# A change to a kernel

A Trainium2 kernel in raw Bass. Each change is traced through the code before it is run; then its result is given, and at the end why.

## The inputs

From the reference program:

~~~python
kernel_name = 'mk_vit_tower_d2_tok_img768_r4_0a89f5'
~~~

The reference program's inputs, by name, type and shape:

~~~text
x: float32 [8, 64, 112, 112]
L0_tok_W: float32 [192, 576]
L0_tok_b: float32 [192]
L0_attn_W_qkv: float32 [192, 576]
L0_attn_W_proj: float32 [192, 192]
L0_attn_b_proj: float32 [192]
L0_attn_temp: float32 [8, 1, 1]
L0_ffn_fc1_w: float32 [768, 192]
L0_ffn_fc1_b: float32 [768]
L0_ffn_fc2_w: float32 [192, 768]
L0_ffn_fc2_b: float32 [192]
L0_ffn_gate_pair: float32 [6, 2, 192]
L0_ffn_atom_in_w: float32 [5, 768, 192]
L0_ffn_atom_in_b: float32 [5, 768]
L0_ffn_atom_out_w: float32 [5, 192, 768]
L0_ffn_atom_out_b: float32 [5, 192]
L0_ffn_balance_bias: float32 [6, 2]
L1_attn_Wq: float32 [192, 192]
L1_attn_Wk: float32 [192, 192]
L1_attn_Wv: float32 [192, 192]
L1_attn_Wu: float32 [192, 192]
L1_attn_Wg: float32 [36, 192]
L1_attn_Wo: float32 [192, 192]
L1_attn_prior_mu: float32 [1, 1, 12, 16]
L1_attn_prior_log_tau: float32 [1, 1, 12, 1]
L1_ffn_ln_w: float32 [192]
L1_ffn_w_router: float32 [192, 16]
L1_ffn_wi: float32 [16, 192, 768]
L1_ffn_wo: float32 [16, 768, 192]
~~~

## The kernel

This version passes the check below. Parts that the changes do not touch are left out, as marked.

~~~python
from contextlib import ExitStack
import numpy as np
import concourse.bass as bass
from concourse import mybir
ALU = mybir.AluOpType
ACT = mybir.ActivationFunctionType
AX = mybir.AxisListType
F32 = mybir.dt.float32
U32 = mybir.dt.uint32
B, CIN, IMG = 8, 64, 112
D = 192
DH = D // 2
OUTW = IMG // 2
T = 2 * OUTW
L = OUTW * OUTW
NC = L // T
NQ = NC // 4
# ... lines 18 to 26 left out
E, CAP = 16, 64
EP = 32
RN, SD, MEAN, PROB = D, D + 1, D + 2, D + 3
ROW = D + 4
TPASS = 4
FAR = float(1 << 20)
NEG = -1.0e30
STAGE_COLUMNS = 10624
# ... lines 35 to 40 stand in the diff
    "mixing": "gram gk prodk prodq t1sb mix att0 norm0",
    "hidden": "hid",
# ... lines 43 to 70 left out
        self.sem, self.names, self.at = sem, names.split(), 0
    def mark(self, instruction, name):
        assert self.names[self.at % len(self.names)] == name, (name, self.names, self.at)
        instruction.then_inc(self.sem, 1)
        self.at += 1
    def value(self, done, name):
        return done * len(self.names) + self.names.index(name) + 1
def build_tower(nc, xin, packed, out, rows, wi, wo_e, nb=B):
    where, total = pack_columns()
    ctx = ExitStack()
    with ctx:
# ... lines 82 to 86 left out
        PS = ctx.enter_context(nc.psum_tensor("PS", [128, 8, 512], F32))
# ... lines 88 to 90 left out
        def bank(k, p, n):
            return PS[0:p, k, 0:n]
# ... lines 93 to 98 left out
        halves = {n: w(n).rearrange("p (k n) -> p k n", k=2)
                  for n in ("wq0", "wk0", "wvT", "wproj", "fc1", "wqkv", "wug", "wo", "router", "atom_in")}
        fc2 = w("fc2").rearrange("p (k n) -> p k n", k=FT)
        ident, tri, ones, zeros = w("ident"), w("tri"), w("ones"), w("zeros")
        cos = w("cos").rearrange("p (c d) -> p c d", d=HD // 2)
        sin = w("sin").rearrange("p (c d) -> p c d", d=HD // 2)
        eps_ln, eps_rms = w("eps")[:, 0:1], w("eps")[:, 1:2]
        U = sb("U", [128, STAGE_COLUMNS])
# ... lines 107 to 119 left out
        hx = h[:, :, 0:D]
        hold_c = sb("hc", [128, NC * D])
        hc = hold_c[0:T, :].rearrange("p (c n) -> p c n", c=NC)
        xs = sb("xs", [128, 2, PLANES, SLAB * OUTW])
        xg = sb("xg", [T, 4, D])
        xh = sb("xh", [T, 4, D])
        xT = sb("xT", [DH, 2, 4, T])
# ... lines 127 to 130 left out
        mv = [sb(f"mv{n}", [T, NC, 2]) for n in range(4)]
        rs = [sb(f"rs{n}", [T, NC]) for n in range(4)]
# ... lines 133 to 188 left out
        qT = stage("qT", [128, 3, 3, T])
        kT = stage("kT", [128, 3, T])
# ... lines 191 to 196 stand in the diff
        prio = stage("prio", [T, E, NC])
        rtmp = stage("rtmp", [T, E, NC])
# ... lines 199 to 201 left out
        rn = sb("rn", [T, NC])
# ... lines 203 to 225 left out
        S = {n: sem(n) for n in (
            "held packed_in atoms_in piece_in x_in0 x_in1 leads_given slots_kept "
            "conv_done conv_out xg_ready gram_read xh_ready turned xt_ready mix_done bias_in att_rsum h1_ready "
            "fc1_done gelu_done patches_done h2_ready ug_done ug_out gates_kept before_kept us_done uprod_done s_kept "
            "qk_done v_done rope_done qk_ready v_out squared rn_ready c_ready v3_ready kt_done qt_done kt_out qt_out "
            "s_done s_out st_done st_out o_done o_out osum_ready osq_out ovar osd_out oln_ready "
# ... lines 232 to 255 left out
        dT = Steps(sem("vector_stats4"), "stat agg keep")
# ... lines 257 to 259 left out
        dI = Steps(sem("vector_rms"), "mean sq ms rn keep")
        dQ = Steps(sem("vector_rstd4"), "one_sd rstd")
        aQ = Steps(sem("scalar_sd4"), "sd")
        aI = Steps(sem("scalar_rms"), "rms")
# ... lines 264 to 272 left out
        def ch(t, i, c, n=1):
            return t[:, bass.ds(4 * i + c, n)]
        def one(ap):
            return ap.rearrange("p a n -> p (a n)")
# ... lines 277 to 281 left out
        def hold(eng):
            eng.sem_inc(S["held"], 1)
# ... lines 284 to 359 left out
        def _(pe):
# ... lines 361 to 423 left out
            def chain_mirror(b):
                pe.wait_ge(dB.sem, dB.value(b, "g1"))
                pB.mark(tr(bank(2, DH, DH), gram[:, 0, DH:D], ident[0:DH, 0:DH]), "mirror")
            def chain_products(b):
                pe.wait_ge(dB.sem, dB.value(b, "g2"))
                for bk, name in ((4, "wk0"), (5, "wq0")):
                    for n in range(2):
                        for k in range(2):
                            m = mm(PS[0:DH, bk, n * D:(n + 1) * D], gram[:, k, n * DH:(n + 1) * DH],
                                   halves[name][:, k, :], start=k == 0, stop=k == 1)
                pB.mark(m, "gw")
            def chain_logits(b):
                pe.wait_ge(dB.sem, dB.value(b, "pq"))
                for n in range(2):
                    for k in range(2):
                        mm(PS[0:DH, 2, n * DH:(n + 1) * DH], halves["wq0"][:, k, n * DH:(n + 1) * DH],
                           gk[:, k, n * DH:(n + 1) * DH], start=k == 0, stop=k == 1)
                for k in range(2):
                    mm(bank(3, DH, D), ones[0:DH, 0:DH], prodk[:, k, :], start=k == 0, stop=k == 1)
                for n in range(2):
                    for k in range(2):
                        m = mm(PS[0:DH, 3, D + n:D + n + 1], prodq[:, k, n * DH:(n + 1) * DH], ones[0:DH, 0:1],
                               start=k == 0, stop=k == 1)
                pB.mark(m, "qk")
# ... lines 448 to 453 left out
            def chain_mixing(b):
                pe.wait_ge(dB.sem, dB.value(b, "t1"))
                for n in range(2):
                    for k in range(2):
# ... lines 458 to 463 stand in the diff
                    chain_products(b)
                    chain_logits(b)
# ... lines 466 to 469 left out
                def stage_c(i, more):
                    q = b * (TPASS * NQ) + i
                    g = b * NQ + i
                    for p in range(2):
                        pe.wait_ge(S["xt_ready"], 2 * q + p + 3)
                        pe.wait_ge(S["h1_ready"], 2 * g + p + 1)
                        tile_pair(p, 6 + p, xT, mix, D).then_inc(S["mix_done"], 1)
                        if more:
                            turn(q + 1, p)
                def route_sums():
                    pe.wait_ge(dR.sem, dR.value(after, "onehot"))
                    flat = onehot[:, :, :].rearrange("p e c -> p (e c)")
                    mm(bank(2, T, E * NC), tri, flat, start=True, stop=True)
# ... lines 483 to 494 stand in the diff
                    hold(pe)
                    for k in range(2):
                        m = tr(PS[0:DH, 5, k * NCLS:(k + 1) * NCLS], xc[:, k * DH:(k + 1) * DH],
# ... lines 498 to 615 left out
            def back(b, more):
# ... lines 617 to 648 left out
                def turn_part(c, n, bk):
                    for k in range(3):
                        t = tr(PS[:, bk, k * T:(k + 1) * T],
                               qk[:, c, n * HL + 4 * k:n * HL + 4 * k + 4, :].rearrange("p h d -> p (h d)"),
# ... lines 653 to 673 stand in the diff
                    if c == 0:
                        pe.wait_ge(S["v_out"], 2 * g + 1)
# ... lines 676 to 680 left out
                def turn_queries(i, c, routed=False):
                    g = b * NQ + i
                    if c and routed:
                        pe.wait_ge(S["rt_xt"], 2 * (g - 2) + c - 1)
# ... lines 685 to 688 left out
                def turn_outputs(i, p, last=False):
                    g = b * NQ + i
                    pe.wait_ge(S["oln_ready"], 2 * g + p + 1)
                    if p:
                        pe.wait_ge(S["ot_out"], 2 * g + 1)
                    else:
                        pe.wait_ge(*((S["o_out"], 4 * g + 5) if last else (S["qt_out"], 4 * g + 5)))
                    for j in range(2):
                        for k in range(2):
                            m = tr(PS[0:DH, 1, (2 * k + j) * T:(2 * k + j + 1) * T],
                                   osum[:, 2 * p + j, k * DH:(k + 1) * DH], ident[0:T, 0:T])
                    m.then_inc(S["ot_done"], 1)
                def project_outputs(i, p, last=False):
                    g = b * NQ + i
                    pe.wait_ge(S["ot_out"], 2 * g + p + 1)
                    if not last and p == 0:
                        pe.wait_ge(S["v_out"], 2 * g + 4)
                    tile_pair(p, p, oT, halves["wo"], D).then_inc(S["wo_done"], 1)
# ... lines 707 to 721 left out
                def new_state(i, c):
                    g = b * NQ + i
                    pe.wait_ge(S["v3_ready"], 4 * g + c + 5)
                    pe.wait_ge(S["st_out"], 4 * g + c + 1)
                    for k in range(3):
                        for j in range(4):
                            m = mm(PS[32 * j:32 * j + 32, 7, k * 3 * HD:(k + 1) * 3 * HD],
                                   qk[:, c, HL + 4 * k + j, :],
                                   v3[:, c, 4 * k + j, :, :].rearrange("p j d -> p (j d)"),
                                   start=False, stop=False, skip_group_check=True)
                    m.then_inc(S["st_done"], 1)
# ... lines 733 to 752 left out
                def outputs(i, c):
                    g = b * NQ + i
                    for j in range(4):
                        pe.wait_ge(S["s_out"], 16 * g + 4 * c + j + 1)
                        for k in range(3):
                            n = 4 * k + j
                            for at in range(0, T, 32):
                                to = min(at + 32, T)
# ... lines 761 to 769 left out
                def stage_h(i, first=False, last=False, routed=False):
# ... lines 771 to 787 left out
                    for c in range(1, 4):
# ... lines 789 to 794 left out
                        else:
                            if not last:
                                pe.wait_ge(S["qt_out"], 4 * (b * NQ + i) + 4)
                                if routed:
                                    pe.wait_ge(S["lg_out"], b * NQ + i)
                                turn_pair(i + 1, 0)
# ... lines 801 to 807 stand in the diff
                    outputs(i, 3)
# ... lines 809 to 811 left out
                stage_h(1)
# ... lines 813 to 840 stand in the diff
            with pe.Fori(0, nb - 1) as b:
# ... lines 842 to 847 stand in the diff
            pR.mark(mm(bank(3, T, E * NC), ones[0:T, 0:T], flat, start=True, stop=True), "sums")
            with pe.Fori(0, NQ) as i:
                fill(nb - 1, i)
# ... lines 851 to 889 left out
        def _(act):
            A = nc.scalar.activation
# ... lines 892 to 898 left out
            def pair_out(q, p, bk):
                act.wait_ge(S["turned"], 2 * q + p + 3)
                A(xT[:, :, 2 * p:2 * p + 2, :], bank(bk, DH, 4 * T).rearrange("p (k c t) -> p k c t", k=2, c=2),
                  ACT.Copy).then_inc(S["xt_ready"], 1)
# ... lines 903 to 905 left out
            def residual(b, i):
                for p in range(2):
                    act.wait_ge(S["res_ready"], 2 * (b * NQ + i) + p + 1)
                    for c in (2 * p, 2 * p + 1):
                        row = one(ch(h, i, c))
                        m = A(hs[:, c, :], row[:, 0:D], ACT.Identity, scale=row[:, SD:SD + 1],
                              bias=row[:, MEAN:MEAN + 1])
                    m.then_inc(S["xs_ready"], 1)
            def conv_deviation(b, i):
# ... lines 915 to 920 stand in the diff
            def chain_exp(b):
# ... lines 922 to 925 left out
            def route_exp(b):
                act.wait_ge(dR.sem, dR.value(b, "shift"))
                aR.mark(A(rtmp[:, :, :], rtmp[:, :, :], ACT.Exp), "exp")
            def front(b, after=None):
# ... lines 930 to 932 left out
                def first_normal(i, p):
# ... lines 934 to 936 left out
                    for c in (2 * p, 2 * p + 1):
                        m = A(xh[:, c, :], one(ch(hc, i, c)), ACT.Identity, scale=ch(rs[0], i, c),
                              bias=ch(nbias0, i, c))
# ... lines 940 to 947 stand in the diff
                def mixed(i):
# ... lines 949 to 959 stand in the diff
                act.wait_ge(dC.sem, dC.value(b * NQ, "keep"))
                deviations(1, aR2, slice(0, 4), "sd0")
                xt_out(b * (TPASS * NQ) + NQ)
                act.wait_ge(dC.sem, dC.value(b * NQ + NQ - 1, "keep"))
                deviations(1, aR2, slice(4, NC), "sd")
                def gelus(i):
                    g = b * NQ + i
                    act.wait_ge(S["patches_done"], 2 * g + 2)
                    for f in range(FT):
                        act.wait_ge(S["fc1_done"], FT * g + f + 1)
                        A(hid[:, f, :, :].rearrange("p c t -> p (c t)"), PS[:, 2 + f % 4, 0:4 * T], ACT.Gelu,
                          bias=w("fc1_b")[:, f:f + 1]).then_inc(S["gelu_done"], 1)
# ... lines 972 to 1002 left out
                act.wait_ge(dD.sem, dD.value(b * NQ + NQ - 1, "keep"))
                deviations(2, aR3, slice(4, NC), "sd")
                def ug_to_sbuf(i, more):
# ... lines 1006 to 1009 left out
                    for p in range(2):
                        act.wait_ge(S["ug_done"], 2 * g + p + 1)
                        A(ug[:, 2 * p:2 * p + 2, :], bank(2 + p, T, 2 * GU).rearrange("p (c n) -> p c n", c=2),
                          ACT.Copy).then_inc(S["ug_out"], 1)
# ... lines 1014 to 1020 left out
                aG.mark(A(gates[:, :, :], gates[:, :, :], ACT.Sigmoid), "gates")
                aG.mark(A(state[:, 0, :, :, :], spread(zeros[:, 0:9 * HD].rearrange("p (k d) -> p k d", k=3), 2, 4),
                          ACT.Copy),
# ... lines 1024 to 1046 stand in the diff
                        act.wait_ge(S["rt_turned"], 2 * (b * NQ + behind) + 2)
                        act.wait_ge(S["x_kept"], b * NQ + behind + 2)
                        hold(act)
                    for p in range(2):
                        act.wait_ge(S["turned"], 2 * q + p + 1)
                        hold(act)
                        for c in (2 * p, 2 * p + 1):
                            m = A(xh[:, c, :], one(ch(hx, i, c)), ACT.Identity, scale=ch(rs[2], i, c),
                                  bias=ch(nbias, i, c))
                        m.then_inc(S["xh_ready"], 1)
                def v_out(i, p):
                    g = b * NQ + i
                    act.wait_ge(S["v3_ready"], 4 * g + 4)
                    act.wait_ge(S["v_done"], 2 * g + p + 1)
                    A(vs[:, 2 * p:2 * p + 2, :], bank((6, 0)[p], T, 2 * D).rearrange("p (c n) -> p c n", c=2),
                      ACT.Copy).then_inc(S["v_out"], 1)
                def square(i, c):
                    g = b * NQ + i
                    act.wait_ge(S["qk_ready"], 4 * g + c + 5)
                    A(rope1[:, c, :, :], qk[:, c, :, 0:HD], ACT.Square).then_inc(S["squared"], 1)
                def roots(i, p):
                    act.wait_ge(dH.sem, dH.value(b * NQ + i, f"ss{p}"))
                    A(nrm[:, 2 * p:2 * p + 2, :], nrm[:, 2 * p:2 * p + 2, :], ACT.Sqrt).then_inc(S["rn_ready"], 1)
# ... lines 1070 to 1077 left out
                def state_out(i, c):
                    act.wait_ge(S["st_done"], 4 * (b * NQ + i) + c + 5)
                    for j in range(4):
                        lanes = slice(32 * j, 32 * j + 32)
                        m = A(state[lanes, (c + 1) % 2, :, j, :],
                              PS[lanes, 7, 0:9 * HD].rearrange("p (k d) -> p k d", k=3), ACT.Copy)
                    m.then_inc(S["st_out"], 1)
# ... lines 1085 to 1091 left out
                def outputs_turned(i, p, bk):
                    act.wait_ge(S["ot_done"], 2 * (b * NQ + i) + p + 1)
                    A(oT[:, :, 2 * p:2 * p + 2, :], bank(bk, DH, 4 * T).rearrange("p (k c t) -> p k c t", k=2, c=2),
                      ACT.Copy).then_inc(S["ot_out"], 1)
                def stage_h(i, first=False, last=False, routed=False):
# ... lines 1097 to 1134 left out
                    state_out(i, 2)
                    if routed:
# ... lines 1137 to 1147 stand in the diff
                normal(0)
                for p in range(2):
                    pair_out(b * (TPASS * NQ) + 3 * NQ, p, 6)
                stage_h(0, first=True)
                stage_h(1)
# ... lines 1153 to 1177 stand in the diff
            with act.Fori(0, nb - 1) as b:
# ... lines 1179 to 1184 stand in the diff
            def rows_turned(e):
                act.wait_ge(S["moe_turned"], e + 1)
# ... lines 1187 to 1190 left out
            def hidden(e):
                act.wait_ge(S["moe_o"], 2 * e + 3)
                for f in (0, 2, 4):
                    act.wait_ge(S["moe_f"], 6 * e + f + 7)
                    A(mh[:, f, :], PS[:, 2 + f % 4, :], ACT.Relu).then_inc(S["moe_ra"], 1)
# ... lines 1196 to 1201 left out
        def _(dve):
            tt, ts, stt = nc.vector.tensor_tensor, nc.vector.tensor_scalar, nc.vector.scalar_tensor_tensor
            red, cp = nc.vector.tensor_reduce, nc.vector.tensor_copy
            def settle(steps, done, name):
                dve.wait_ge(steps.sem, steps.value(done, name))
# ... lines 1207 to 1293 left out
            def conv_normal(b, i):
                g = b * NQ + i
                dve.wait_ge(aA.sem, aA.value(g, "sd"))
# ... lines 1297 to 1314 left out
                    conv_normal(0, i)
            def chain_gram(b):
# ... lines 1317 to 1325 stand in the diff
                dB.mark(tt(prodk[:, :, :], gw[0], halves["wk0"], ALU.mult), "pk")
                dB.mark(tt(prodq[:, :, :], gw[1], halves["wq0"], ALU.mult), "pq")
            def chain_logits(b):
# ... lines 1329 to 1340 left out
            def chain_softmax(b):
# ... lines 1342 to 1344 left out
                nc.vector.reciprocal(rsum[:, :], rsum[:, :]).then_inc(S["att_rsum"], 1)
                dve.wait_ge(S["att_rsum"], b + 1)
                dB.mark(tt(att0[:, :, :], att0[:, :, :], spread(rsum[:, :], 2, DH), ALU.mult), "att")
            def chain_projected(b):
                dve.wait_ge(pB.sem, pB.value(b, "t1"))
                dB.mark(cp(t1sb[:, :, :], bank(2, DH, 2 * D).rearrange("p (k n) -> p k n", k=2)), "t1")
# ... lines 1351 to 1356 stand in the diff
                dR.mark(tt(lg[:, :, :], lg[:, :, :], spread(rn[:, :], 1, E), ALU.mult), "scale")
                settle(dR, b, "scale")
# ... lines 1359 to 1369 left out
            def route_prob(b):
                dve.wait_ge(aR.sem, aR.value(b, "exp"))
                dR.mark(red(prob[:, :], rtmp[:, :, :].rearrange("p e c -> p c e"), AX.X, ALU.add), "psum")
                settle(dR, b, "psum")
                dR.mark(nc.vector.reciprocal(prob[:, :], prob[:, :]), "prob")
                settle(dR, b, "prob")
                dR.mark(tt(prs[:, :], prob[:, :], rn[:, :], ALU.mult), "prs")
                dR.mark(cp(h[:, :, PROB], prob[:, :]), "keepp")
            def route_order(b):
                dve.wait_ge(pR.sem, pR.value(b, "sums"))
                flat = [t[:, :, :].rearrange("p e c -> p (e c)") for t in (prio, rtmp, onehot)]
                dR.mark(nc.vector.tensor_tensor_scan(flat[0], w("reset")[:, 0:E * NC], bank(3, T, E * NC), 0.0,
                                                     ALU.mult, ALU.add), "scan")
                settle(dR, b, "scan")
                dR.mark(tt(flat[0], flat[0], bank(3, T, E * NC), ALU.subtract), "excl")
                settle(dR, b, "excl")
                dR.mark(tt(flat[0], flat[0], bank(2, T, E * NC), ALU.add), "prio")
            def route_places(b):
# ... lines 1388 to 1397 left out
                dR.mark(ts(posx[:, :], posx[:, :], w("poff")[:, bass.ds(b, 1)], None, ALU.add), "posx")
                settle(dR, b, "posx")
# ... lines 1400 to 1412 stand in the diff
                        dve.wait_ge(S["bias_in"], 2 * NQ * b + i + 1)
                        dve.wait_ge(S["mix_done"], 2 * g + p + 3)
                        add_pair(i, p, 6 + p, x=hc, to=hc).then_inc(S["h1_ready"], 1)
                    prepare_next()
                    dve.wait_ge(S["h1_ready"], 2 * g + 4)
                    stats(dC, g, i, 1, x=hc)
# ... lines 1419 to 1421 left out
                def first_normal():
                    dve.wait_ge(S["h1_ready"], 2 * NQ * b + 2 * NQ + 2)
                    dve.wait_ge(aR2.sem, aR2.value(b, "sd0"))
                    dR2.mark(nc.vector.reciprocal(rs[1][:, 0:4], rs[1][:, 0:4]), "rstd0")
                    settle(dR2, b, "rstd0")
                    dE.mark(cp(cres[:, :], h_class), "h")
# ... lines 1428 to 1442 stand in the diff
                def patches(b, after):
                    def next_quad(i):
                        normalise(b * (TPASS * NQ) + NQ + i + 1, i + 1, 1, x=hc)
                    def fed(i, amid=lambda: None, more_picks=True):
# ... lines 1447 to 1450 left out
                        for p in range(2):
                            dve.wait_ge(S["bias_in"], 2 * NQ * b + NQ + i + 1)
                            dve.wait_ge(S["patches_done"], 2 * g + p + 3)
                            add_pair(i, p, 6 + p, x=hc).then_inc(S["h2_ready"], 1)
# ... lines 1455 to 1461 left out
                    if after is not None:
                        route_places(after)
                        dve.wait_ge(S["x_kept"], NQ * after + NQ + 1)
# ... lines 1465 to 1546 left out
                    dve.wait_ge(aR3.sem, aR3.value(b, "sd"))
# ... lines 1548 to 1571 left out
            def back(b, more):
# ... lines 1573 to 1668 left out
                def deviation(i, p):
                    pair = slice(2 * p, 2 * p + 2)
                    dve.wait_ge(S["osd_out"], 2 * (b * NQ + i) + p + 1)
                    dL.mark(nc.vector.reciprocal(ost[:, pair, :], ost[:, pair, :]), f"rec{p}")
                def projected(i, p):
                    g = b * NQ + i
# ... lines 1675 to 1697 stand in the diff
                    stats(dT, g, i, 3)
                def stage_h(i, first=False, last=False, behind=False):
                    if behind:
                        dve.wait_ge(S["turned"], 2 * (b * (TPASS * NQ) + 3 * NQ + i) + 4)
# ... lines 1702 to 1728 left out
                    weigh(i, 1, last)
                    masked(i, 3)
# ... lines 1731 to 1785 stand in the diff
            route_places(nb - 1)
            dve.wait_ge(S["x_kept"], NQ * nb + 1)
            with dve.Fori(0, NQ) as i:
                picks(nb - 1, i)
                unrouted(nb - 1, i)
                dve.wait_ge(S["slots_done"], 4 * (NQ * (nb - 1) + i) + 8)
                slots_sum(nb - 1)
            dve.wait_ge(S["slots_kept"], NQ * nb + 1)
# ... lines 1794 to 1799 left out
            cp(sidx[:, :, :], empty[:, :, :].rearrange("p b e -> p e b")).then_inc(S["index_ready"], 1)
# ... lines 1801 to 1836 left out
        def _(pool):
            tt, ts, cp = nc.gpsimd.tensor_tensor, nc.gpsimd.tensor_scalar, nc.gpsimd.tensor_copy
            pool.wait_ge(S["packed_in"], 16)
            give_leads(pool, gates_kept=1, v3_ready=4, qk_ready=4, slots_done=4)
            def add_bias(b, i, ready, name, x):
                pool.wait_ge(S["xh_ready"], ready)
                tt(ch(x, i, 0, 4), ch(x, i, 0, 4), spread(w(name), 1, 4), ALU.add).then_inc(S["bias_in"], 1)
            def scaled(b, i):
                for p in range(2):
                    pool.wait_ge(S["res_ready"], 2 * (b * NQ + i) + p + 1)
                    tt(xo[:, 2 * p:2 * p + 2, :], ch(hx, i, 2 * p, 2), spread(w("lnw")[0:T], 1, 2), ALU.mult)\
                        .then_inc(S["xo_ready"], 1)
            def image(b, after=None):
                if after is not None:
                    pool.wait_ge(S["x_kept"], NQ * after + NQ + 1)
                    hold(pool)
                with pool.Fori(0, NQ) as i:
                    add_bias(b, i, 2 * (b * (TPASS * NQ) + i) + 2, "bproj", hc)
                with pool.Fori(0, NQ) as i:
                    if after is not None:
                        scaled(after, i)
                    add_bias(b, i, 2 * (b * (TPASS * NQ) + NQ + i) + 2, "fc2_b", hc)
# ... lines 1859 to 1863 left out
                cp(usum[0:1, 0, :], taumu[0:1]).then_inc(S["before_kept"], 1)
                with pool.Fori(0, NQ) as i:
# ... lines 1866 to 1873 left out
                    cp(ch(gates, i, 0, 4), ug[:, :, D:GU]).then_inc(S["gates_kept"], 1)
                def rotated(i, c):
                    g = b * NQ + i
                    pool.wait_ge(S["rope_done"], 4 * g + c + 1)
                    pool.wait_ge(S["st_done"], 4 * g + c + 1)
# ... lines 1879 to 1944 left out
            image(0)
            with pool.Fori(1, nb) as b:
                image(b, after=b - 1)
            pool.wait_ge(S["x_kept"], NQ * nb + 1)
            with pool.Fori(0, NQ) as i:
                scaled(nb - 1, i)
            pool.wait_ge(S["index_ready"], 1)
            pool.wait_ge(S["rows_written"], 16 * NQ * nb + 16)
            pool.wait_ge(S["out_written"], 16 * NQ * nb + 16)
            def gather(e, s, n, first=False):
                if not first:
                    pool.wait_ge(S["moe_y"], 2 * e)
                cp(gi[s][:, :], gidx[:, bass.ds(e, 1), :].rearrange("p a b -> p (a b)")).then_inc(S["gi_ready"], 1)
# ... lines 1958 to 1963 left out
            def scatter(e, k2, s, first=False):
                if not first:
                    pool.wait_ge(S[f"scattered{s}"], 64 * k2)
                cp(si[s][:, :], sidx[:, bass.ds(e, 1), :].rearrange("p a b -> p (a b)")).then_inc(S["si_ready"], 1)
# ... lines 1968 to 2038 left out
        "router": _ktiles(np.pad(a["L1_ffn_w_router"], ((0, 0), (0, EP - E))), DH),
# ... lines 2040 to 2077 left out
~~~

## The check

Each version is built for the chip and then run in the instruction-level simulator with its race detector on. The run must end, and the outputs must be finite and agree with the reference within bounds. A version can fail by a data race, a semaphore race, a deadlock, NaN or inf, wrong values, a read of memory that it has not written, or a refusal by the build. The simulator fills memory that was never written with NaN and refuses most reads of bytes that still belong to an earlier tile.

## Change 1, to the kernel above

~~~diff
--- before.py
+++ after.py
@@ -35,6 +35,7 @@
 STARTS = {"class": 2692, "sums": 2692, "route": 2692, "kept": 5228, "logits": 10176}
 PIECE = 15
 PIECE_AT = 7728
+XR_AT = 6528
 GRAM_AT = 144
 GROUPS = {
     "attend": "att o3 vs osum v3 qT kT",
@@ -191,6 +192,7 @@
         state = sb("state", [128, 2, 3, 4, 3 * HD])
         ost = sb("ost", [T, 4, HL])
         oT = xT
+        xR = U[0:DH, XR_AT:XR_AT + 2 * 4 * T].rearrange("p (k c t) -> p k c t", k=2, c=4)
         osq = U[0:T, o3_at + 3 * HL * 3 * HD:o3_at + 3 * HL * 3 * HD + 2 * D].rearrange("p (c n) -> p c n", c=2)
         lg = stage("lg", [T, E, NC])
         onehot = stage("onehot", [T, E, NC])
@@ -458,6 +460,25 @@
                         m = mm(PS[0:DH, 3, n * D:(n + 1) * D], halves["wvT"][:, k, n * DH:(n + 1) * DH],
                                t1sb[:, k, :], start=k == 0, stop=k == 1)
                 pB.mark(m, "mix")
+            def router_turn(b, n, p, bk, x):
+                pe.wait_ge(S["rt_xh"], 2 * (b * NQ + n) + p + 1)
+                for j in range(2):
+                    for k in range(2):
+                        t = tr(PS[0:DH, bk, (2 * k + j) * T:(2 * k + j + 1) * T],
+                               x[:, 2 * p + j, k * DH:(k + 1) * DH], ident[0:T, 0:T])
+                t.then_inc(S["rt_turned"], 1)
+            def router_logits(b, n, bk, x):
+                pe.wait_ge(S["rt_xt"], 2 * (b * NQ + n) + 2)
+                for c in range(4):
+                    for k in range(2):
+                        m = mm(PS[0:T, bk, 4 * T + c * E:4 * T + (c + 1) * E], x[:, k, c, :], halves["router"][:, k, 0:E],
+                               start=k == 0, stop=k == 1)
+                m.then_inc(S["lg_done"], 1)
+            def last_turned(b):
+                for p in range(2):
+                    router_turn(b, NQ - 1, p, 4 + p, xg)
+            def last_logits(b):
+                router_logits(b, NQ - 1, 4, xR)
             def front(b, after=None):
                 if after is None:
                     chain_mirror(b)
@@ -483,12 +504,14 @@
                     pR.mark(mm(bank(3, T, E * NC), ones[0:T, 0:T], flat, start=True, stop=True), "sums")
                 for p in range(2):
                     turn(b * (TPASS * NQ), p)
-                stage_c(0, True)
-                if after is not None:
-                    route_sums()
-                with pe.Fori(1, NQ - 1) as i:
-                    stage_c(i, True)
-                stage_c(NQ - 1, False)
+                for i in range(NQ):
+                    stage_c(i, i < NQ - 1)
+                    if after is not None and i == 1:
+                        last_turned(after)
+                    if after is not None and i == 2:
+                        last_logits(after)
+                    if after is not None and i == 4:
+                        route_sums()
                 def class_turned():
                     pe.wait_ge(dE.sem, dE.value(b, "xc"))
                     pe.wait_ge(S["gelu_done"], FT * NQ * b + 4)
@@ -653,21 +676,9 @@
                                ident[0:T, 0:T])
                     return t
                 def turn_routed(n, p):
-                    g = b * NQ + n
-                    pe.wait_ge(S["rt_xh"], 2 * g + p + 1)
-                    for j in range(2):
-                        for k in range(2):
-                            t = tr(PS[0:DH, 6, (2 * k + j) * T:(2 * k + j + 1) * T],
-                                   xh[:, 2 * p + j, k * DH:(k + 1) * DH], ident[0:T, 0:T])
-                    t.then_inc(S["rt_turned"], 1)
-                def logits(n):
-                    g = b * NQ + n
-                    pe.wait_ge(S["rt_xt"], 2 * g + 2)
-                    for c in range(4):
-                        for k in range(2):
-                            m = mm(PS[0:T, 6, 4 * T + c * E:4 * T + (c + 1) * E], xT[:, k, c, :], halves["router"][:, k, 0:E],
-                                   start=k == 0, stop=k == 1)
-                    m.then_inc(S["lg_done"], 1)
+                    router_turn(b, n, p, 6, xh)
+                def logits(n, x=xT):
+                    router_logits(b, n, 6, x)
                 def turn_keys(i, c):
                     g = b * NQ + i
                     pe.wait_ge(S["qk_ready"], 4 * g + c + 5)
@@ -801,7 +812,10 @@
                             if more:
                                 gram_behind(i)
                         outputs(i, c - 1)
-                        new_state(i, c)
+                        if last and c == 3:
+                            pe.sem_inc(S["st_done"], 1)
+                        else:
+                            new_state(i, c)
                     if not last:
                         turn_pair(i + 1, 1)
                     carried(i, 3, last)
@@ -813,28 +827,23 @@
                 with pe.Fori(2, NQ - 1) as i:
                     stage_h(i, routed=True)
                 stage_h(NQ - 1, last=True, routed=True)
+                if more:
+                    chain_mirror(b + 1)
                 pe.wait_ge(S["lg_out"], b * NQ + NQ - 1)
                 turn_routed(NQ - 2, 0)
+                if more:
+                    chain_products(b + 1)
                 pe.wait_ge(S["rt_xt"], 2 * (b * NQ + NQ - 2) + 1)
                 turn_routed(NQ - 2, 1)
-                logits(NQ - 2)
                 turn_outputs(NQ - 1, 0, last=True)
-                if more:
-                    chain_mirror(b + 1)
-                    chain_products(b + 1)
-                turn_outputs(NQ - 1, 1, last=True)
-                project_outputs(NQ - 1, 0, last=True)
+                logits(NQ - 2, xR)
                 if more:
                     chain_logits(b + 1)
+                project_outputs(NQ - 1, 0, last=True)
+                turn_outputs(NQ - 1, 1, last=True)
                 project_outputs(NQ - 1, 1, last=True)
-                pe.wait_ge(S["lg_out"], b * NQ + NQ)
-                turn_routed(NQ - 1, 0)
-                pe.wait_ge(S["rt_xt"], 2 * (b * NQ + NQ - 1) + 1)
-                turn_routed(NQ - 1, 1)
                 if more:
                     chain_projected(b + 1)
-                logits(NQ - 1)
-                if more:
                     chain_mixing(b + 1)
             conv_stage()
             front(0)
@@ -842,6 +851,8 @@
                 back(b, more=True)
                 front(b + 1, after=b)
             back(nb - 1, more=False)
+            last_turned(nb - 1)
+            last_logits(nb - 1)
             pe.wait_ge(dR.sem, dR.value(nb - 1, "onehot"))
             flat = onehot[:, :, :].rearrange("p e c -> p (e c)")
             mm(bank(2, T, E * NC), tri, flat, start=True, stop=True)
@@ -915,6 +926,32 @@
                 act.wait_ge(dA.sem, dA.value(b * NQ + i, "keep"))
                 hold(act)
                 aA.mark(A(ch(rs[0], i, 0, 4), ch(mv[0], i, 0, 4)[:, :, 1], ACT.Sqrt, bias=eps_ln[0:T]), "sd")
+            def router_deviation(b, n):
+                act.wait_ge(dT.sem, dT.value(b * NQ + n, "keep"))
+                hold(act)
+                aQ.mark(A(ch(rs[3], n, 0, 4), ch(mv[3], n, 0, 4)[:, :, 1], ACT.Sqrt, bias=eps_ln[0:T]), "sd")
+            def router_rows(b, n, x):
+                act.wait_ge(S["rt_xh"], 2 * (b * NQ + n) + 2)
+                hold(act)
+                A(ch(hx, n, 0, 4), x[:, :, :], ACT.Copy).then_inc(S["x_kept"], 1)
+            def router_turned(b, n, p, bk, to):
+                act.wait_ge(S["rt_turned"], 2 * (b * NQ + n) + p + 1)
+                A(to[:, :, 2 * p:2 * p + 2, :], bank(bk, DH, 4 * T).rearrange("p (k c t) -> p k c t", k=2, c=2),
+                  ACT.Copy).then_inc(S["rt_xt"], 1)
+            def router_kept(b, n, bk):
+                act.wait_ge(S["lg_done"], b * NQ + n + 1)
+                hold(act)
+                A(lg[:, :, bass.ds(4 * n, 4)].rearrange("p e c -> p c e"),
+                  PS[0:T, bk, 4 * T:4 * T + 4 * E].rearrange("p (c e) -> p c e", c=4), ACT.Copy)\
+                    .then_inc(S["lg_out"], 1)
+            def last_turned(b):
+                for p in range(2):
+                    router_turned(b, NQ - 1, p, 4 + p, xR)
+                router_rows(b, NQ - 1, xg)
+            def last_kept(b):
+                router_kept(b, NQ - 1, 4)
+                act.wait_ge(dI.sem, dI.value(b, "ms"))
+                aI.mark(A(rn[:, :], rn[:, :], ACT.Sqrt, bias=eps_rms[0:T]), "rms")
             def chain_norm(b):
                 act.wait_ge(pB.sem, pB.value(b, "qk"))
                 aB.mark(A(norm0[:, :], bank(3, DH, D + 2), ACT.Sqrt), "norm")
@@ -940,8 +977,8 @@
                     m.then_inc(S["xh_ready"], 1)
                 act.wait_ge(dA.sem, dA.value(b * NQ + NQ - 1, "nbias"))
                 if after is not None:
-                    act.wait_ge(S["rt_turned"], 2 * NQ * b)
-                    act.wait_ge(S["x_kept"], NQ * b + 1)
+                    act.wait_ge(S["rt_turned"], 2 * NQ * b - 2)
+                    act.wait_ge(S["x_kept"], NQ * b)
                     hold(act)
                 for p in range(2):
                     first_normal(0, p)
@@ -949,11 +986,16 @@
                     for p in range(2):
                         pair_out(b * (TPASS * NQ) + i, p, p)
                         first_normal(i + 1, p)
-                mixed(0)
-                if after is not None:
-                    route_exp(after)
-                with act.Fori(1, NQ - 1) as i:
+                for i in range(NQ - 1):
                     mixed(i)
+                    if after is not None and i == 0:
+                        router_deviation(after, NQ - 1)
+                    if after is not None and i == 1:
+                        last_turned(after)
+                    if after is not None and i == 2:
+                        last_kept(after)
+                    if after is not None and i == 3:
+                        route_exp(after)
                 xt_out(b * (TPASS * NQ) + NQ - 1)
                 def deviations(n, steps, chunks, name):
                     steps.mark(A(rs[n][:, chunks], mv[n][:, chunks, 1], ACT.Sqrt, bias=eps_ln[0:T]), name)
@@ -1024,23 +1066,13 @@
                         "state0")
             def back(b, more):
                 def deviation_routed(n):
-                    act.wait_ge(dT.sem, dT.value(b * NQ + n, "keep"))
-                    hold(act)
-                    aQ.mark(A(ch(rs[3], n, 0, 4), ch(mv[3], n, 0, 4)[:, :, 1], ACT.Sqrt, bias=eps_ln[0:T]), "sd")
+                    router_deviation(b, n)
                 def x_out(n):
-                    act.wait_ge(S["rt_xh"], 2 * (b * NQ + n) + 2)
-                    hold(act)
-                    A(ch(hx, n, 0, 4), xh[:, :, :], ACT.Copy).then_inc(S["x_kept"], 1)
-                def routed_turned(n, p):
-                    act.wait_ge(S["rt_turned"], 2 * (b * NQ + n) + p + 1)
-                    A(xT[:, :, 2 * p:2 * p + 2, :], bank(6, DH, 4 * T).rearrange("p (k c t) -> p k c t", k=2, c=2),
-                      ACT.Copy).then_inc(S["rt_xt"], 1)
+                    router_rows(b, n, xh)
+                def routed_turned(n, p, to=xT):
+                    router_turned(b, n, p, 6, to)
                 def logits_kept(n):
-                    act.wait_ge(S["lg_done"], b * NQ + n + 1)
-                    hold(act)
-                    A(lg[:, :, bass.ds(4 * n, 4)].rearrange("p e c -> p c e"),
-                      PS[0:T, 6, 4 * T:4 * T + 4 * E].rearrange("p (c e) -> p c e", c=4), ACT.Copy)\
-                        .then_inc(S["lg_out"], 1)
+                    router_kept(b, n, 6)
                 def normal(i, behind=None):
                     q = b * (TPASS * NQ) + 3 * NQ + i
                     if behind is not None:
@@ -1137,11 +1169,16 @@
                         logits_kept(i - 2)
                     if not last:
                         pair_out(b * (TPASS * NQ) + 3 * NQ + i + 1, 0, 6)
+                    if last:
+                        deviation_routed(i - 1)
                     square_outputs(i, 0)
                     deviation(i, 0)
-                    if not first:
+                    if not first and not last:
                         deviation_routed(i - 1)
-                    state_out(i, 3)
+                    if last:
+                        act.sem_inc(S["st_out"], 1)
+                    else:
+                        state_out(i, 3)
                     if not last:
                         pair_out(b * (TPASS * NQ) + 3 * NQ + i + 1, 1, 6)
                 act.wait_ge(dR3.sem, dR3.value(b, "nbias"))
@@ -1153,25 +1190,18 @@
                 with act.Fori(2, NQ - 1) as i:
                     stage_h(i, routed=True)
                 stage_h(NQ - 1, last=True, routed=True)
+                routed_turned(NQ - 2, 0, xR)
+                x_out(NQ - 2)
                 square_outputs(NQ - 1, 1)
-                routed_turned(NQ - 2, 0)
+                routed_turned(NQ - 2, 1, xR)
                 deviation(NQ - 1, 1)
-                routed_turned(NQ - 2, 1)
-                x_out(NQ - 2)
+                outputs_turned(NQ - 1, 0, 1)
                 logits_kept(NQ - 2)
-                outputs_turned(NQ - 1, 0, 1)
+                if more:
+                    chain_norm(b + 1)
                 outputs_turned(NQ - 1, 1, 1)
                 if more:
-                    chain_norm(b + 1)
-                deviation_routed(NQ - 1)
-                if more:
                     chain_exp(b + 1)
-                x_out(NQ - 1)
-                for p in range(2):
-                    routed_turned(NQ - 1, p)
-                logits_kept(NQ - 1)
-                act.wait_ge(dI.sem, dI.value(b, "ms"))
-                aI.mark(A(rn[:, :], rn[:, :], ACT.Sqrt, bias=eps_rms[0:T]), "rms")
             with act.Fori(0, NQ) as i:
                 conv_deviation(0, i)
             front(0)
@@ -1179,6 +1209,9 @@
                 back(b, more=True)
                 front(b + 1, after=b)
             back(nb - 1, more=False)
+            router_deviation(nb - 1, NQ - 1)
+            last_turned(nb - 1)
+            last_kept(nb - 1)
             route_exp(nb - 1)
             with act.Fori(0, NQ) as i:
                 residual(nb - 1, i)
@@ -1317,9 +1350,10 @@
                 dve.wait_ge(S["gram_read"], NQ * b + NQ + 1)
                 dB.mark(cp(gram[:, 0, :], PS[0:DH, 7, GRAM_AT:GRAM_AT + D]), "g0")
                 dB.mark(cp(gram[:, 1, DH:D], PS[0:DH, 7, GRAM_AT + D:GRAM_AT + D + DH]), "g1")
-            def chain_products(b):
+            def chain_mirrored(b):
                 dve.wait_ge(pB.sem, pB.value(b, "mirror"))
                 dB.mark(cp(gram[:, 1, 0:DH], bank(2, DH, DH)), "g2")
+            def chain_products(b):
                 dve.wait_ge(pB.sem, pB.value(b, "gw"))
                 gw = [bank(k, DH, 2 * D).rearrange("p (k n) -> p k n", k=2) for k in (4, 5)]
                 dB.mark(cp(gk[:, :, :], gw[0]), "gk")
@@ -1351,6 +1385,33 @@
             def chain_mixing(b):
                 dve.wait_ge(pB.sem, pB.value(b, "mix"))
                 dB.mark(cp(mix[:, :, :], bank(3, DH, 2 * D).rearrange("p (k n) -> p k n", k=2)), "mix")
+            def router_scale(b, n):
+                dve.wait_ge(aQ.sem, aQ.value(b * NQ + n, "sd"))
+                hold(dve)
+                dQ.mark(ts(ch(h, n, 0, 4)[:, :, SD], ch(rs[3], n, 0, 4), 1.0, None, ALU.add), "one_sd")
+                dQ.mark(nc.vector.reciprocal(ch(rs[3], n, 0, 4), ch(rs[3], n, 0, 4)), "rstd")
+            def router_pair(b, n, p, x):
+                if p == 0:
+                    settle(dQ, b * NQ + n, "rstd")
+                hold(dve)
+                for c in (2 * p, 2 * p + 1):
+                    m = ts(x[:, c, :], one(ch(hx, n, c)), one(ch(mv[3], n, c)[:, :, 0:1]), ch(rs[3], n, c),
+                           ALU.subtract, ALU.mult)
+                m.then_inc(S["rt_xh"], 1)
+            def last_routed(b):
+                router_scale(b, NQ - 1)
+                for p in range(2):
+                    router_pair(b, NQ - 1, p, xg)
+            def last_square(b):
+                dI.mark(cp(h[:, :, MEAN], mv[3][:, :, 0]), "mean")
+                dI.mark(tt(rn[:, :], rs[3][:, :], rs[3][:, :], ALU.mult), "sq")
+                settle(dI, b, "sq")
+                dI.mark(tt(rn[:, :], rn[:, :], mv[3][:, :, 1], ALU.mult), "ms")
+            def last_rms(b):
+                dve.wait_ge(aI.sem, aI.value(b, "rms"))
+                dI.mark(nc.vector.reciprocal(rn[:, :], rn[:, :]), "rn")
+                settle(dI, b, "rn")
+                dI.mark(cp(h[:, :, RN], rn[:, :]), "keep")
             def route_choice(b):
                 dve.wait_ge(S["lg_out"], NQ * b + NQ + 1)
                 by_chunk = lg[:, :, :].rearrange("p e c -> p c e")
@@ -1400,13 +1461,12 @@
             def front(b, after=None):
                 if after is None:
                     chain_gram(b)
+                    chain_mirrored(b)
                     chain_products(b)
                     chain_logits(b)
                     chain_softmax(b)
                     chain_projected(b)
                     chain_mixing(b)
-                else:
-                    route_choice(after)
                 def mixed(i, prepare_next):
                     g = b * NQ + i
                     for p in range(2):
@@ -1428,15 +1488,19 @@
                     dE.mark(ts(xc[:, :], h_class, mv[1][0:NCLS, 0, 0:1], rs[1][0:NCLS, 0:1], ALU.subtract, ALU.mult),
                             "xc")
                     next_quad(-1)
-                mixed(0, lambda: None)
-                if after is not None:
-                    route_prob(after)
-                mixed(1, lambda: None)
-                if after is not None:
-                    route_order(after)
-                with dve.Fori(2, NQ - 1) as i:
-                    mixed(i, lambda: None)
-                mixed(NQ - 1, first_normal)
+                for i in range(NQ):
+                    mixed(i, first_normal if i == NQ - 1 else lambda: None)
+                    if after is not None and i == 0:
+                        last_routed(after)
+                    if after is not None and i == 1:
+                        last_square(after)
+                    if after is not None and i == 2:
+                        last_rms(after)
+                        route_choice(after)
+                    if after is not None and i == 3:
+                        route_prob(after)
+                    if after is not None and i == 4:
+                        route_order(after)
                 dve.wait_ge(aR2.sem, aR2.value(b, "sd"))
                 dR2.mark(nc.vector.reciprocal(rs[1][:, 4:NC], rs[1][:, 4:NC]), "rstd")
                 settle(dR2, b, "rstd")
@@ -1675,23 +1739,9 @@
                     dve.wait_ge(S["wo_done"], 2 * g + p + 1)
                     add_pair(i, p, p).then_inc(S["h3_ready"], 1)
                 def routed_scale(n):
-                    g = b * NQ + n
-                    dve.wait_ge(aQ.sem, aQ.value(g, "sd"))
-                    hold(dve)
-                    dQ.mark(ts(ch(h, n, 0, 4)[:, :, SD], ch(rs[3], n, 0, 4), 1.0, None, ALU.add), "one_sd")
-                    dQ.mark(nc.vector.reciprocal(ch(rs[3], n, 0, 4), ch(rs[3], n, 0, 4)), "rstd")
+                    router_scale(b, n)
                 def routed_pair(n, p):
-                    if p == 0:
-                        settle(dQ, b * NQ + n, "rstd")
-                    hold(dve)
-                    for c in (2 * p, 2 * p + 1):
-                        m = ts(xh[:, c, :], one(ch(hx, n, c)), one(ch(mv[3], n, c)[:, :, 0:1]), ch(rs[3], n, c),
-                               ALU.subtract, ALU.mult)
-                    m.then_inc(S["rt_xh"], 1)
-                def routed(n):
-                    routed_scale(n)
-                    for p in range(2):
-                        routed_pair(n, p)
+                    router_pair(b, n, p, xh)
                 def h3_stats(i):
                     g = b * NQ + i
                     dve.wait_ge(S["h3_ready"], 2 * g + 4)
@@ -1731,55 +1781,50 @@
                     if not first:
                         h3_stats(i - 1)
                     weigh(i, 2, last)
+                    if last and more:
+                        dve.wait_ge(S["st_out"], 4 * (b * NQ + NQ))
+                        hold(dve)
+                        chain_gram(b + 1)
                     variance(i, 0)
+                    if last:
+                        dve.wait_ge(S["rt_turned"], 2 * (b * NQ + NQ - 3) + 2)
+                        dve.wait_ge(S["x_kept"], b * NQ + NQ - 1)
+                        hold(dve)
+                        routed_scale(NQ - 2)
                     deviation(i, 0)
+                    if last:
+                        routed_pair(NQ - 2, 0)
                     weigh(i, 3, last)
                 stage_h(0, first=True)
                 stage_h(1)
                 with dve.Fori(2, NQ - 1) as i:
                     stage_h(i, behind=True)
                 stage_h(NQ - 1, last=True, behind=True)
-                def hidden_behind():
-                    dve.wait_ge(S["rt_turned"], 2 * (b * NQ + NQ - 3) + 2)
-                    dve.wait_ge(S["x_kept"], b * NQ + NQ - 1)
-                    hold(dve)
-                    routed(NQ - 2)
-                hidden_behind()
                 if more:
-                    dve.wait_ge(S["st_out"], 4 * (b * NQ + NQ) + 1)
-                    hold(dve)
-                    chain_gram(b + 1)
+                    chain_mirrored(b + 1)
+                routed_pair(NQ - 2, 1)
                 variance(NQ - 1, 1)
+                if more:
+                    chain_products(b + 1)
                 deviation(NQ - 1, 1)
                 if more:
-                    chain_products(b + 1)
+                    chain_logits(b + 1)
                 projected(NQ - 1, 0)
                 projected(NQ - 1, 1)
-                h3_stats(NQ - 1)
-                if more:
-                    chain_logits(b + 1)
-                dve.wait_ge(S["rt_turned"], 2 * (b * NQ + NQ - 2) + 2)
-                dve.wait_ge(S["x_kept"], b * NQ + NQ)
-                hold(dve)
-                routed(NQ - 1)
-                dI.mark(cp(h[:, :, MEAN], mv[3][:, :, 0]), "mean")
-                dI.mark(tt(rn[:, :], rs[3][:, :], rs[3][:, :], ALU.mult), "sq")
-                settle(dI, b, "sq")
-                dI.mark(tt(rn[:, :], rn[:, :], mv[3][:, :, 1], ALU.mult), "ms")
                 if more:
                     chain_softmax(b + 1)
                     chain_projected(b + 1)
                     chain_mixing(b + 1)
-                dve.wait_ge(aI.sem, aI.value(b, "rms"))
-                dI.mark(nc.vector.reciprocal(rn[:, :], rn[:, :]), "rn")
-                settle(dI, b, "rn")
-                dI.mark(cp(h[:, :, RN], rn[:, :]), "keep")
+                h3_stats(NQ - 1)
             conv_stage()
             front(0)
             with dve.Fori(0, nb - 1) as b:
                 back(b, more=True)
                 front(b + 1, after=b)
             back(nb - 1, more=False)
+            last_routed(nb - 1)
+            last_square(nb - 1)
+            last_rms(nb - 1)
             route_choice(nb - 1)
             route_prob(nb - 1)
             route_order(nb - 1)
~~~

### Trace

1. The diff, hunk by hunk.
- XR_AT = 6528; `xR` is a view of U, columns 6528 to 7424, on 96 partitions.
- PE gets `router_turn`, `router_logits`, `last_turned` (banks 4 and 5, reads xg) and `last_logits` (bank 4, reads xR).
- PE front: `stage_c` is unrolled over 7 quads, with `last_turned` after quad 1, `last_logits` after 2 and `route_sums` after 4.
- PE back: the last `new_state(i, 3)` becomes `pe.sem_inc(S["st_done"], 1)`. The tail is reordered, and the last quad's turns and logits leave it.
- ACT: router helpers. Front waits become `rt_turned` 2*NQ*b-2 and `x_kept` NQ*b. `router_deviation`, `last_turned`, `last_kept` and `route_exp` follow `mixed(0..3)`. The last `state_out` becomes a `sem_inc` on st_out.
- DVE: `chain_mirrored` is split off. `last_routed`, `last_square`, `last_rms` and the route steps go into the front after `mixed(0..4)`. `chain_gram` and the scaling of quad NQ-2 move into the last stage_h.
- After the last back, each of the three engines gets the last-quad steps. No hunk touches the pool block.

2. Constants: L = 56*56 = 3136, T = 112, NC = 28, NQ = 7, nb = 8. xR needs 2*4*112 = 896 columns and ends at 7424, below PIECE_AT 7728. The other stage starts that could overlap it are left out, so the map cannot be closed here.

3. PSUM of the moved steps. `last_turned` writes columns 0 to 447 of banks 4 and 5. The logits take columns 448 to 511 of bank 4, one 2 KiB bank exactly. `stage_c` mixes into 6 and 7, ACT's `pair_out` reads turns in 0 and 1, and `route_sums` uses 2 and 3. On these lines the banks are distinct. `class_turned` uses bank 5 later and first waits on dE "xc", which DVE marks within `mixed(6)`.

4. Can ACT's bare increment of st_out meet DVE's wait early? `new_state(g, c)` waits 4g+c+1 and the old `chain_gram` wait was 4*(b*NQ+NQ)+1, so the semaphore carries a lead of 1. The new wait 4*(b*NQ+NQ) is reached by `state_out(6, 2)`. The bare increment follows ACT's `deviation(i, 0)`, whose partner `variance(i, 0)` is issued by DVE only after the new wait. The variance wait itself is left out; given that order it cannot come early.

5. PE's bare increment of st_done is a sequencer step after `outputs(6, 2)`. The Trainium skill's PSUM page says that a sequencer-only increment may fire while an earlier matmul is in flight. `state_out(6, 2)` waits 4g+7, which `new_state(6, 2)` should supply. Whether a wait in between already proves that matmul complete depends on left-out lines. This stays a possible semaphore fault, not a certain one.

6. Front ordering among PE, ACT and DVE, for image b = 1, after = 0. DVE: `mixed(0)`, `last_routed(0)`, `mixed(1)`, `last_square`, `mixed(2)`, `last_rms`. ACT: `mixed(0)`, deviation, `mixed(1)`, `last_turned`, `mixed(2)`, `last_kept`. PE: `stage_c(0)`, `stage_c(1)`, `last_turned`, `stage_c(2)`, `last_logits`. ACT's deviation feeds `router_scale`; `router_pair` feeds PE's turn; ACT copies it out; the logits follow. Among these three alone each producer precedes its consumer.

7. The fourth engine reads x_kept. How many x_kept increments exist when the front starts? The lead comes from the removed DVE line: before `routed(NQ - 1)` it waited x_kept b*NQ+NQ, at which point 6 quads of image b can be kept, so the lead is 1. ACT's own `b * NQ + behind + 2` gives the same lead. At the end of back(0) the old code reached 7+1 = 8. The new back keeps quads 0 to 5 and reaches 7. ACT's changed wait `NQ * b` = 7 fits.

8. The pool in `image(1, after=0)` still begins with `pool.wait_ge(S["x_kept"], NQ * after + NQ + 1)`, value 8, ahead of its first `add_bias`. The eighth count comes from ACT's `router_rows(b, NQ - 1, xg)` inside `last_turned`, after `mixed(1)`. It waits `S["rt_xh"], 2 * (b * NQ + n) + 2` = 14.

9. Who raises rt_xh to 14? DVE's `router_pair(0, 6, 1, xg)` in `last_routed(0)`, issued after `mixed(0, ...)`. `mixed(0)` of image 1 first waits `S["bias_in"], 2 * NQ * b + i + 1` = 15. The pool has given bias_in 7+7 = 14 in image 0.

10. Does bias_in hold a lead that would meet 15? The incrementing engine is the pool, whose `give_leads` names only gates_kept, v3_ready, qk_ready and slots_done. The counts agree with none: image 0, quad 0 waits 1, the number after its own bias add, and the patches wait 2*NQ*b+NQ+i+1 likewise. So 15 needs the first `add_bias` of image 1.

11. The cycle: pool waits x_kept 8; ACT's row copy waits rt_xh 14; DVE's `last_routed` stands behind `mixed(0)`; `mixed(0)` waits bias_in 15; the pool gives that only past its x_kept wait. Queues issue in order and no other line supplies these counts. Before the change, `x_out(NQ - 1)` and `routed(NQ - 1)` ran in back, so x_kept reached 8 before DVE entered the front.

12. PE cannot loosen it. `stage_c(0)` can issue, but its bank copy in DVE's `add_pair` sits behind the same bias wait. All later images would have the same cycle; image 0 has after None and escapes.

13. Forecast: the unseen xR overlap and the bare st_done increment are possible faults. The four-link cycle at the front of image 1 holds on every schedule with nb = 8 and is expected to stop the run before outputs exist. A deadlock is the likely first failure.

Verdict before the run: it deadlocks (chance of passing: 3 in 100).

### Result

The version failed with a data race.

~~~text
RaceCondition: Single-core race (core 0)
READ(U) without proper synchronization with prior op WRITE(U) which is Pool instruction #241, but this READ is only synchronized with Pool instructions through #240.
Prior Instruction I-14703 :  PL TensorTensor out=[dt.float32@U_set+8256:[[10624, 112], [1, 576]]] in=[dt.float32@U_set+5568:[[10624, 112], [16, 12], [0, 3], [1, 16]], dt.float32@ck_set+108:[[144, 112], [1, 36], [0, 16]]] op=AluOpType.mult  update:S[v3_ready]++1
Current Instruction I-3535 :  PE Matmult wait:S[s_out]>=R[PE_tmp_3532] out=[dt.float32@PS_set:[[4096, 32], [1, 48]]] in=[dt.float32@U_set+8256:[[10624, 112], [1, 48]], dt.float32@U_set+1344:[[10624, 112], [1, 32]]] start_tensor_calc=False stop_tensor_calc=True tile_size=(128, 32) tile_position=(0, 0) 
~~~

## Trying a fix

Pool #241 writes U+8256, v3 chunk 3, and increments v3_ready; PE I-3535 reads it in `outputs(i, 3)`, synchronised only through Pool #240. `outputs` waits s_out, not v3_ready. The removed `new_state(NQ - 1, 3)` waited v3_ready for 4g+8 and st_out for 4g+4; the bare st_done increment kept neither. PE needs both before that increment. The second places it after `state_out(i, 2)`, hence after that copy's st_done wait, closing step 5's doubt. Waiting here restores the old order without the state matmuls into bank 7.

The same omission of moved order makes steps 8 to 11's cycle: Pool waits x_kept 8 before the bias that DVE's `mixed(0)` needs. Only `scaled` reads hx, so the wait belongs between the two loops.

~~~diff
--- before.py
+++ after.py
@@ -814,4 +814,6 @@
                         outputs(i, c - 1)
                         if last and c == 3:
+                            pe.wait_ge(S["v3_ready"], 4 * (b * NQ + i) + 8)
+                            pe.wait_ge(S["st_out"], 4 * (b * NQ + i) + 4)
                             pe.sem_inc(S["st_done"], 1)
                         else:
@@ -1893,9 +1895,9 @@
                         .then_inc(S["xo_ready"], 1)
             def image(b, after=None):
+                with pool.Fori(0, NQ) as i:
+                    add_bias(b, i, 2 * (b * (TPASS * NQ) + i) + 2, "bproj", hc)
                 if after is not None:
                     pool.wait_ge(S["x_kept"], NQ * after + NQ + 1)
                     hold(pool)
-                with pool.Fori(0, NQ) as i:
-                    add_bias(b, i, 2 * (b * (TPASS * NQ) + i) + 2, "bproj", hc)
                 with pool.Fori(0, NQ) as i:
                     if after is not None:
~~~

PE's v3_ready wait covers all four chunks, and st_out 4g+4 is reachable from `state_out(i, 2)` without the bare increment. Pool can now supply bias_in 15; DVE and ACT can then raise x_kept to 8 before Pool enters `scaled`. Each bias add still follows xh_ready. The remaining risks are a left-out use of the columns of xR or xg, and an order that the old Pool wait supplied indirectly. A pass is likely, though not certain. Chance of passing: 72 in 100.

The patched version failed with a data race.

~~~text
RaceCondition: Single-core race (core 0)
WRITE(U) without proper synchronization with prior op READ(U) which is PE instruction #28390, but this WRITE is only synchronized with PE instructions through #28389.
Prior Instruction I-6887 :  PE Matmult wait:S[rt_xt]>=112 out=[dt.float32@PS_set+2496:[[4096, 112], [1, 16]]] in=[dt.float32@W_set+8230:[[18624, 96], [1, 16]], dt.float32@U_set+6528:[[10624, 96], [1, 112]]] start_tensor_calc=True stop_tensor_calc=False tile_size=(128, 128) tile_position=(0, 0) 
Current Instruction I-15125 :  PL TensorTensor out=[dt.float32@U_set+6188:[[10624, 112], [1, 384]]] in=[dt.float32@h_set:R[Pool_tmp_15132][[5488, 112], [196, 2], [1, 192]], dt.float32@W_set+8036:[[18624, 112], [0, 2], [1, 192]]] op=AluOpType.mult  update:S[xo_ready]++1
~~~

### A second try, on top of the first

The first race is gone and the run reaches the last image; a fault that it hid now shows. rt_xt >= 112 is 2 * (7 * 7 + 6) + 2, so I-6887 is `last_logits(nb - 1)` reading xR from U+6528. The reported instruction of Pool's `scaled(nb - 1, i)` writes xo at 6188 to 6571, over its first columns. Pool is synchronised through #28389, one instruction short: x_kept follows only the turns, and `res_ready` (its raising line is left out) evidently does not cover the logits. The change set this off by moving their input from xT to xR. In `image`, the last bias add of the first loop waits on ACT past `last_kept`, so only the closing path lacks the order. Pool must wait there for lg_out NQ * nb + 1, which ACT raises after lg_done.

~~~diff
--- before.py
+++ after.py
@@ -1994,4 +1994,5 @@
                 image(b, after=b - 1)
             pool.wait_ge(S["x_kept"], NQ * nb + 1)
+            pool.wait_ge(S["lg_out"], NQ * nb + 1)
             with pool.Fori(0, NQ) as i:
                 scaled(nb - 1, i)
~~~

The wait orders every `scaled` write of the last image after all reads of xR. `route_choice(nb - 1)` already waits for the same count, 57, so the value is reachable; ACT's last logits copy needs nothing from Pool's closing loop, and no later lg_out increment is printed. Seven images have run through the moved front without a report. What remains is the left-out closing work and the value comparison, so a pass is likely. Chance of passing: 86 in 100.

The patched version passed the check.

The last run reports no race once Pool's closing loop follows `lg_out`; the patched version was not run on a chip. It cures the reported faults and keeps the moved tail. Neither the st_out wait nor the moved bias loop was tested alone. "Only `scaled` reads hx" holds for Pool's printed lines, not for the kernel: `router_pair` reads hx too. What `res_ready` covers rests on left-out lines.

## Why change 1 failed

Two rules decide the case. A wait serves every later access on its engine that relies on it, so when a call leaves, each of its waits that a later access still relies on must stay or be replaced. `new_state(i, 3)` had covered `outputs(i, 3)`; `new_state(i, 2)` left the count one short.

The second rule is that a buffer laid over another needs an order between the last read of the one and the first write of the other. Before the change the last quad's logits read xT, which has storage of its own, so `scaled` could write xo without regard to them. Once they read xR, x_kept no longer sufficed, because it proves the turns and the row copy, not the logits.

The messages give the rule that an unordered read and write of the same bytes by two engines are a race. The Trainium skill's architecture page calls unsynchronized access by parallel engines a real hazard, so a chip could multiply stale values, or let xo overwrite logits input still being read.

The trace in hindsight. Step 5 stood at the right line but asked only whether the bare st_done increment could fire early, and never listed the waits that left with `new_state(i, 3)`. Its doubt is answered in the patched version by the wait on st_out 4g+4 before the increment.

Step 2 placed xR at 6528 to 7424 and said that the map could not be closed. The overlap with xo did fail, in the closing path of the last image.

Steps 8 to 11 trace a cycle at the front of image 1. The patched version lacks it, since its bproj `add_bias` loop now precedes the x_kept wait. The cycle itself was never reached in a run. Step 13 was wrong to name a deadlock as the likely first failure, and so was the verdict. It ranked by certainty alone: back(0) comes before front(1), so the race is met first.

To carry over. When a call is replaced by a bare semaphore increment, list every wait inside the removed call and check which later reads on that engine relied on it. Here a PE read of the chunk Pool had just written did. When a read moves to a shared buffer, check the next writer on every path, the closing one included.
